# A change to a kernel

A Trainium2 kernel in raw Bass for eight cores. Each change is traced through the code before it is run; then its result is given, and at the end why.

## The inputs

The reference program's inputs, by name, type and shape, before any split over the cores:

~~~text
L0_attn_x: float32 [32, 512, 256]
L0_attn_ln_w: float32 [256]
L0_attn_ln_b: float32 [256]
L0_attn_w_xproj: float32 [256, 192]
L0_attn_w_dt: float32 [64, 256]
L0_attn_b_dt: float32 [256]
L0_attn_A_log: float32 [256, 64]
L0_attn_Dp: float32 [256]
L0_attn_w_out: float32 [256, 256]
L0_ffn_Win: float32 [256, 64]
L0_ffn_bin_: float32 [64]
L0_ffn_W1: float32 [64, 16]
L0_ffn_b1: float32 [64, 16]
L0_ffn_W2: float32 [64, 16]
L0_ffn_b2: float32 [64]
L0_ffn_Wout: float32 [64, 256]
L0_ffn_bout: float32 [256]
~~~

## The kernel

This version passes the check below. Parts that the changes do not touch are left out, as marked.

~~~python
import concourse.bass as bass
from concourse import mybir
from contextlib import ExitStack
F32 = mybir.dt.float32
BF16 = mybir.dt.bfloat16
ALU = mybir.AluOpType
ACT = mybir.ActivationFunctionType
AX = mybir.AxisListType
class Signal:
    def __init__(self, handle, per_tile, tiles):
        self.handle, self.per_tile, self.tiles = handle, per_tile, tiles
class Step:
    setup = None
    def __init__(self, r):
        self.r = r
    def of(self, signal, tile, count=None):
        per = signal.per_tile
        value = min(per * (self.r + tile) + (per if count is None else count), per * signal.tiles)
        return (signal.handle, value) if value > 0 else (self.setup.handle, 1)
def build(nc, x, per_row, x_proj, dt_proj, out_proj, bout, out, NS, M, INNER):
    TOKENS, D = x.shape
    P = 128
    H2 = D // P
    RANK = dt_proj.shape[0] - 1
    SEQ = 512
    TILES = TOKENS // P
    TC = 64
    CHUNKS = TOKENS // TC
    SEQ_TILES = SEQ // P
    G = 4
    QD = P // G
    QT = TC // G
    PARTS = 3 * H2
    TERMS = 3 * PARTS
    W = TC + 1
    UNITS = 8
    UC = P // UNITS
    NK = INNER // 2
    EPS = 1e-5
    WEIGHT_LOADS = 2
    LOAD_FIRST_DX = 4
    LEAD, LAG = 3, 2
    RING = 5
    C_RING = 4
    FIRST_STATS_X, STATS_X, NORM_X, TURN_X, SCALE_X = 0, (5, 6, 7), 2, 7, 8
    REST_U = 1
    PROJECT, B_REST, B_MIDDLE, B_LAST, SUM_DT, TAKE_T = 13, 13, 15, 15, 15, 15
    EXP_T, SUM_U, LN_U, RECIP_U, TURN_DX_FIRST, TURN_DX = 0, 1, 2, 3, 4, 9
    DX_REST, DELTA_FIRST = 9, 8
    FIRST_INPUTS = (15,15,15,15,15,15,15,15)
    Y_TURN, PLACE_C = 2, 4
    MIX, ADD_X = (13, 14), (13, 14, 15)
    LAST_Y_PARTS, LAST_Y_SUM = 2, (8, 11)
    LAST_Y, LAST_MIX, LAST_TILE = 4, 6, {7: (0, 1), 8: (2, 3), 10: (4, 5)}
    TURN_X1, COPY_X1, SUM_S, HIDDEN = 4, 4, 5, (5, 6, 7, 8)
    SUM_G, BIAS_G, SUM_F, ADD_X1 = (9, 10), 10, 12, 11
    assert H2 * NS == P and RANK + NS == P and H2 * M == P and UC * TC == 1024
    ctx = ExitStack()
    with ctx:
        def sb(name, shape, dt=F32):
            return ctx.enter_context(nc.sbuf_tensor(name, shape, dt))
        def sig(name, per_tile=1):
            return Signal(ctx.enter_context(nc.semaphore(name)), per_tile, TILES)
        delta_dram = nc.dram_tensor("delta_parts", (TILES, PARTS, P * P), BF16, kind="Internal").ap()
        dx_dram = nc.dram_tensor("dx_parts", (TILES, PARTS, P * P), BF16, kind="Internal").ap()
        b_dram = nc.dram_tensor("b_parts", (TILES, PARTS, P * P), BF16, kind="Internal").ap()
        a_dram = nc.dram_tensor("a_parts", (1, PARTS, P * P), BF16, kind="Internal").ap()
        state = sb("state", [P, 2, P, W])
        decay = sb("decay", [P, 4, UC, W])
        a_rows = sb("a_rows", [P, QD, P], BF16)
        b_rows = sb("b_rows", [P, 2, QT, P], BF16)
        delta_rows = sb("delta_rows", [P, 2, G, QD // 2, TC], BF16)
        dx_rows = sb("dx_rows", [P, 2, G, QT, P], BF16)
        c_cols = sb("c_cols", [P, 2, TC, 32])
        x_in = sb("x_in", [P, D])
        x_ln = sb("x_ln", [P, D])
        root_diag = sb("root_diag", [P, P])
        xn_t = sb("xn_t", [P, 2, H2, P])
        xd_t = sb("xd_t", [P, RING, H2, P])
        sp_t = sb("sp_t", [P, H2, P])
        sp_ln = sb("sp_ln", [P, H2, P])
        sp_e = sb("sp_e", [P, H2, P])
        sp_u = sb("sp_u", [P, H2, P])
        sp_c = sb("sp_c", [P, H2, P])
        sp_r = sb("sp_r", [P, H2, P])
        delta_parts = sb("delta_parts_sb", [P, 3, H2, P], BF16)
        dx_parts = sb("dx_parts_sb", [P, H2, 3, P], BF16)
        b_parts = sb("b_parts_sb", [P, 3, H2, P], BF16)
        dx_tok = sb("dx_tok", [P, H2, P])
        b_tok = sb("b_tok", [P, NS])
        c_t = sb("c_t", [P, C_RING, P])
        dtr_t = sb("dtr_t", [RANK + 1, P])
        y_tok = sb("y_tok", [P, P])
        z_t = sb("z_t", [P, H2, P])
        x_res = sb("x_res", [P, D])
        x1 = sb("x1", [P, D])
        x1_ln = sb("x1_ln", [P, D])
        x1_t = x1_ln[:, :].rearrange("p (h t) -> p h t", h=H2)
        hidden = sb("hidden", [P, NK, P])
        g_t = sb("g_t", [P, P])
        a_parts = hidden[:, 0:3, :].rearrange("p n t -> p (n t)").bitcast(BF16)\
                                   .rearrange("p (a h c) -> p a h c", a=3, h=H2)
        a_exp = hidden[:, 3, :].rearrange("p (h n) -> p h n", h=H2)
        y_out = sb("y_out", [P, D])
        stats = sb("stats", [P, 3, 6])
        moments = sb("moments", [P, 3, 2])
        rstd = sb("rstd", [P, 3, 2])
        wdt_sb = sb("wdt_sb", [RANK + 1, D])
        bout_sb = sb("bout_sb", [P, D])
        ident = sb("ident", [P, P])
        w2_diag = sb("w2_diag", [P, NK, M])
        g_bias = sb("g_bias", [P, 1])
        hidden_bias = sb("hidden_bias", [P, NK])
        def parts_of(packed, shapes):
            views, at = [], 0
            for a, b in shapes:
                views.append(packed[:, at:at + a * b].rearrange("p (a b) -> p a b", a=a))
                at += a * b
            assert at == packed.shape[1]
            return views
# ... lines 121 to 123 left out
        x_proj_sb = sb("x_proj_sb", list(x_proj.shape))
        wx_sb, = parts_of(x_proj_sb, ((H2, RANK + 2 * NS),))
        out_proj_sb = sb("out_proj_sb", list(out_proj.shape))
        wout_sb, win_sb, fout_sb = parts_of(out_proj_sb, ((H2, D), (H2, P), (1, D)))
        x_rec = sb("x_rec", [P, 1])
        minus_half = sb("minus_half", [P, 2])
        def ps(name, shape):
            return ctx.enter_context(nc.psum_tensor(name, shape, F32))
# ... lines 132 to 134 left out
        tr_ps = ps("tr_ps", [P, 512])
        proj_ps = ps("proj_ps", [P, 512])
        post_ps = ps("post_ps", [P, 512])
        (per_row_loaded, weights_loaded, ident_zeroed, ident_made, rows_zeroed, a_rows_zeroed, c_zeroed,
         setup_dve, setup_act, setup_done, a_split, a_written, a_loaded, ffn_setup, ffn_biased, diag_made,
         ffn_ready, late_weights) = (
            sig(name, 0) for name in (
                "per_row_loaded", "weights_loaded", "ident_zeroed", "ident_made", "rows_zeroed", "a_rows_zeroed",
                "c_zeroed", "setup_dve", "setup_act", "setup_done", "a_split", "a_written", "a_loaded", "ffn_setup",
                "ffn_biased", "diag_made", "ffn_ready", "late_weights"))
        exponent_filled = sig("exponent_filled", 16)
        decay_made = sig("decay_made", 16)
        input_filled = sig("input_filled", 16)
        input_placed = sig("input_placed", 16)
        first_placed = [sig(f"first_placed{p}", 0) for p in range(2)]
        scanned = sig("scanned", 16)
        carried = sig("carried", 4)
        c_placed = sig("c_placed", 4)
        y_summed = sig("y_summed", 2)
        y_copied = sig("y_copied", 2)
        y_turned = sig("y_turned", 2)
        z_made = sig("z_made", 2)
        b_written = sig("b_written", 64)
        delta_written = sig("delta_written", 32)
        dx_written = sig("dx_written", 64)
        delta_loaded = [sig(f"delta_loaded{h}", 128) for h in range(2)]
        rows_loaded = [sig(f"rows_loaded{k}", 128) for k in range(2)]
        x_loaded = sig("x_loaded", 16)
        stats_made = sig("stats_made", 5)
        rstd_made = sig("rstd_made")
        normed = sig("normed")
        root_placed = sig("root_placed")
        x_turned = sig("x_turned")
        x_scaled = sig("x_scaled", 4)
        projected = sig("projected")
        proj_copied = sig("proj_copied", 2)
        dt_summed = sig("dt_summed")
        t_taken = sig("t_taken", 2)
        e_made = sig("e_made")
        u_made = sig("u_made")
        ln_made = sig("ln_made")
        r_made = sig("r_made")
        softplus_steps = sig("softplus_steps", 5)
        delta_cast = sig("delta_cast")
        delta_rest = sig("delta_rest", 3)
        dx_turned = sig("dx_turned")
        dx_cast = sig("dx_cast")
        dx_rest = sig("dx_rest")
        dx_last = sig("dx_last", 2)
        b_cast = sig("b_cast", 2)
        b_rest = sig("b_rest")
        b_last = sig("b_last")
        res_loaded = sig("res_loaded", 16)
        mixed = sig("mixed")
        x1_steps = sig("x1_steps", 4)
        x1_normed = sig("x1_normed", 2)
        x1_biased = sig("x1_biased")
        x1_turned = sig("x1_turned")
        x1_copied = sig("x1_copied")
        s_summed = sig("s_summed")
        hidden_made = sig("hidden_made", NK)
        g_summed = sig("g_summed")
        g_made = sig("g_made")
        f_summed = sig("f_summed")
        out_made = sig("out_made")
        out_stored = sig("out_stored", 16)
        def is_tile(j):
            return 0 <= j < TILES
        def is_chunk(c):
            return 0 <= c < CHUNKS
        def slot_before(st, k, s):
            if s > 0:
                return st, k, s - 1
            return (st, 0, UNITS - 1) if k else (Step(st.r - 1), 1, UNITS - 1)
        def first_chunk(st, k):
            return 2 * st.r + k + 1 == 0
        def first_input_ps(s):
            return exponent_ps if s % 2 == 0 else input_ps
        def last_chunk(st, k):
            return 2 * st.r + k == CHUNKS - 1
        def exponent_of(st, k, s):
            return input_ps if last_chunk(st, k) and s % 2 else exponent_ps
        def first_units(st, slot):
            return [u for u in range(UNITS) if st.r == -1 and FIRST_INPUTS[u] == slot]
        def y_slot(st, k, after):
            return UNITS * k + after if st.r < TILES or k == 0 else LAST_Y + after // 2
        def mix_slot(st, h):
            return MIX[h] if st.r < TILES else LAST_MIX
        def post_of(st, tile):
            return post_ps if st.r + tile < TILES - 1 else input_ps[:, 512:]
        def x1_of(st, tile):
            return x1 if st.r + tile < TILES - 1 else x_in
        def run_finish(finish, st, slot):
            if st.r > TILES and slot in sum(LAST_TILE.values(), ()):
                return
            finish(st, slot)
            for s in LAST_TILE.get(slot, ()) if st.r == TILES else ():
                finish(Step(TILES + 1), s)
        def run_steps(step):
            for i in range(-LEAD, TILES + LAG):
                step(Step(i))
        def every_part_thrice(dram):
            return dram.unsqueeze(1).broadcast_to([PARTS, 3, dram.shape[1]])
        def all_parts_thrice(dram):
            return dram.unsqueeze(0).broadcast_to([3, PARTS, dram.shape[1]])
        def token_group(dram, g):
            return dram[:, g * 2 * QT * P:(g + 1) * 2 * QT * P].rearrange("r (q c) -> q r c", c=P)
        def normalise(eng, st, n, src, dst, signal, tile):
            eng.wait_ge(*st.of(signal, tile, 1))
            eng.tensor_scalar(dst[:, :], src[:, :], moments[:, n, 0:1], rstd[:, n, 1:2],
                              ALU.subtract, ALU.mult).then_inc(signal.handle, 1)
        OLD = LEAD - 1
        def softplus_rest_of_u(dve, st):
            dve.wait_ge(*st.of(u_made, OLD))
            dve.wait_ge(*st.of(softplus_steps, OLD - 1, 4))
            dve.scalar_tensor_tensor(sp_c[:, :, :], sp_u[:, :, :], -1.0, sp_e[:, :, :], ALU.add, ALU.subtract)\
               .then_inc(softplus_steps.handle, 1)
        def softplus_sum(eng, st):
            eng.wait_ge(*st.of(r_made, OLD))
            eng.wait_ge(*st.of(softplus_steps, OLD, 1))
            eng.tensor_tensor(sp_c[:, :, :], sp_c[:, :, :], sp_r[:, :, :], ALU.mult).then_inc(softplus_steps.handle, 1)
            eng.wait_ge(*st.of(softplus_steps, OLD, 2))
            eng.tensor_tensor(sp_c[:, :, :], sp_ln[:, :, :], sp_c[:, :, :], ALU.subtract)\
               .then_inc(softplus_steps.handle, 1)
            eng.wait_ge(*st.of(softplus_steps, OLD, 3))
            eng.tensor_tensor(sp_t[:, :, :], sp_t[:, :, :], sp_c[:, :, :], ALU.add).then_inc(softplus_steps.handle, 1)
            eng.wait_ge(*st.of(softplus_steps, OLD, 4))
            eng.tensor_tensor(sp_e[:, :, :], sp_t[:, :, :], xn_t[:, (st.r + OLD) % 2, :, :], ALU.mult)\
               .then_inc(softplus_steps.handle, 1)
        def rest_of_delta(eng, st):
            eng.wait_ge(*st.of(delta_cast, OLD))
            eng.wait_ge(*st.of(softplus_steps, OLD))
            eng.tensor_tensor(sp_t[:, :, :], sp_t[:, :, :], delta_parts[:, 0, :, :], ALU.subtract)\
               .then_inc(delta_rest.handle, 1)
            eng.wait_ge(*st.of(delta_rest, OLD, 1))
            eng.tensor_copy(delta_parts[:, 1, :, :], sp_t[:, :, :]).then_inc(delta_rest.handle, 1)
            eng.wait_ge(*st.of(delta_rest, OLD, 2))
            eng.tensor_tensor(delta_parts[:, 2, :, :], sp_t[:, :, :], delta_parts[:, 1, :, :], ALU.subtract)\
               .then_inc(delta_rest.handle, 1)
        def rest_of_dx(eng, st):
            eng.wait_ge(*st.of(dx_rest, OLD))
            eng.tensor_copy(dx_parts[:, :, 1, :], dx_tok[:, :, :]).then_inc(dx_last.handle, 1)
            eng.wait_ge(*st.of(dx_last, OLD, 1))
            eng.tensor_tensor(dx_parts[:, :, 2, :], dx_tok[:, :, :], dx_parts[:, :, 1, :], ALU.subtract)\
               .then_inc(dx_last.handle, 1)
        def first_of_all(st):
            return st.r + OLD == 0
        def dx_slot(st):
            return TURN_DX_FIRST if first_of_all(st) else TURN_DX
        def dx_in_psum():
            return proj_ps[:, 0:D].rearrange("p (h g q) -> p h q g", h=H2, g=G)
        def by_row_groups(tokens):
            return tokens.rearrange("p h (q g) -> p h q g", g=G)
        def b_in_psum():
            return proj_ps[:, P:P + NS]
        def both_blocks(a):
            return b_parts[:, a, :, :].rearrange("p h (b c) -> p (h b) c", c=NS)[:, 0:2 * H2:3, :]
        def load_dx(queue, st, k):
            if not is_chunk(2 * st.r + 2 + k):
                return
            queue.wait_ge(*st.of(dx_written, 1))
            queue.wait_ge(*st.of(input_filled, 0, 8 * k + 8))
            for g in range(G):
                lo = (2 * g + k) * QT * P
                queue.dma_start(dx_rows[32 * g:32 * g + TERMS, k, g, :, :].rearrange("p q c -> p (q c)"),
                             all_parts_thrice(dx_dram[st.r + 1, :, lo:lo + QT * P])
                             ).then_inc(rows_loaded[k].handle, 16)
        def write_dx(queue, st):
            queue.wait_ge(*st.of(dx_last, 2))
            for g in range(G):
                queue.dma_start(token_group(dx_dram[st.r + 2], g),
                             dx_parts[g:P:G, :, :, :].rearrange("p h a c -> p (h a) c")
                             ).then_inc(dx_written.handle, 16)
# ... lines 308 to 310 left out
        def _(sp):
# ... lines 312 to 314 left out
            def write_a():
                sp.wait_ge(a_split.handle, 1)
                for h in range(H2):
                    sp.dma_start(a_dram[:, 3 * h:3 * h + 3, :].rearrange("o a (p c) -> p (o a) c", c=P),
                                 a_parts[:, :, h, :]).then_inc(a_written.handle, 16)
            def load_a():
                sp.wait_ge(a_written.handle, 16 * H2)
                sp.wait_ge(a_rows_zeroed.handle, 1)
                for g in range(G):
                    sp.dma_start(a_rows[32 * g:32 * g + TERMS, :, :].rearrange("p q c -> p (q c)"),
                                 all_parts_thrice(a_dram[0, :, g * QD * P:(g + 1) * QD * P])
                                 ).then_inc(a_loaded.handle, 16)
            def load_delta(st, k, half):
                if not is_chunk(2 * st.r + k):
                    return
                sp.wait_ge(*st.of(exponent_filled, 0, 8 * (k - 1) + 4 * (half + 1)))
                for g in range(G):
                    lo = k * P * TC + (g * QD + half * (QD // 2)) * TC
                    sp.dma_start(delta_rows[32 * g:32 * g + TERMS, half, g, :, :].rearrange("p q t -> p (q t)"),
                                 every_part_thrice(delta_dram[st.r, :, lo:lo + QD // 2 * TC])
                                 ).then_inc(delta_loaded[half].handle, 16)
            def load_b(st, k):
                if not is_chunk(2 * st.r + 2 + k):
                    return
                sp.wait_ge(*st.of(b_written, 1))
                sp.wait_ge(*st.of(input_filled, 0, 8 * k + 8))
                for g in range(G):
                    lo = (2 * g + k) * QT * P
                    sp.dma_start(b_rows[32 * g:32 * g + TERMS, k, :, :].rearrange("p q c -> p (q c)"),
                                 every_part_thrice(b_dram[st.r + 1, :, lo:lo + QT * P])
                                 ).then_inc(rows_loaded[k].handle, 16)
            def write_b(st):
                sp.wait_ge(*st.of(b_last, 2))
                for g in range(G):
                    sp.dma_start(token_group(b_dram[st.r + 2], g),
                                 b_parts[g:P:G, :, :, :].rearrange("p a h c -> p (a h) c")
                                 ).then_inc(b_written.handle, 16)
            def write_delta(st):
                sp.wait_ge(*st.of(delta_rest, 2))
                for k in range(2):
                    sp.dma_start(
                        delta_dram[st.r + 2, :, k * P * TC:(k + 1) * P * TC].rearrange("r (p t) -> p r t", t=TC),
                        delta_parts[:, :, :, k * TC:(k + 1) * TC].rearrange("p a h t -> p (a h) t")
                    ).then_inc(delta_written.handle, 16)
            def load_x(tile):
                sp.dma_start(x_in[:, :], x[tile * P:(tile + 1) * P, :]).then_inc(x_loaded.handle, 16)
            def next_x(st):
                sp.wait_ge(*st.of(normed, LEAD))
                load_x(st.r + LEAD + 1)
# ... lines 364 to 406 left out
            first_steps()
            for i in range(TILES + LAG):
                step(Step(i))
            for written in (out_stored, b_written, delta_written, dx_written):
                sp.wait_ge(written.handle, written.per_tile * TILES)
        @block.tensor
        def _(pe):
            mm = pe.matmul
            pe.wait_ge(setup_done.handle, 1)
            def exponent(st, k, s):
                pe.wait_ge(*st.of(decay_made, 0, 8 * k + s - (1 if last_chunk(st, k) and s > 0 else 0)))
                if last_chunk(st, k) and s == 1:
                    pe.wait_ge(*st.of(input_placed, 0, UNITS))
                if st.r == 0 and k == 0 and s == 0:
                    pe.wait_ge(first_placed[0].handle, UNITS // 2)
                if s % 4 == 0:
                    pe.wait_ge(*st.of(delta_loaded[s // 4], 0, 64 * (k + 1)))
                for q in range(4 * s, 4 * s + 4):
                    last = mm(exponent_of(st, k, s)[:, (q % 4) * G * TC:(q % 4 + 1) * G * TC], a_rows[:, q, :],
                              delta_rows[:, s // 4, :, q % (QD // 2), :], start=True, stop=True)
                last.then_inc(exponent_filled.handle, 1)
            def scan_input(st, k, s):
# ... lines 429 to 439 left out
                for n in range(2):
                    q = 2 * s + n
                    last = mm(filled[:, n * 512:(n + 1) * 512], b_rows[:, kn, q, :],
                              dx_rows[:, kn, :, q, :], start=True, stop=True)
                last.then_inc(input_filled.handle, 1)
            def last_y_sum(st, part):
# ... lines 446 to 450 left out
                for q in range(QT):
                    for g in range(G):
                        t = QT * g + q
                        last = mm(input_ps[32 * g:32 * g + 32, ch], c_cols[:, 1, t, :], state[:, 1, ch, 1 + G * q + g],
                                  start=(q == 0), stop=(q == QT - 1))
                if part == LAST_Y_PARTS - 1:
                    last.then_inc(y_summed.handle, 1)
            def turn_y(st, k):
                pe.wait_ge(*st.of(y_copied, 0, k - 1))
                if k == 0:
                    pe.wait_ge(*st.of(t_taken, LEAD - 1))
                else:
                    pe.wait_ge(*st.of(x_scaled, LEAD))
                pe.transpose(tr_ps[:, 0:P], y_tok[:, :], ident[:, :]).then_inc(y_turned.handle, 1)
            def y_sum(st, k, s):
# ... lines 466 to 470 left out
                for n in range(2):
                    for g in range(G):
                        t = QT * g + 2 * s + n
                        last = mm(y_ps[32 * g:32 * g + 32, 0:P], c_cols[:, kp, t, :], state[:, kp, :, 1 + G * (2 * s + n) + g],
                                  start=(s == 0 and n == 0), stop=(s == UNITS - 1 and n == 1))
                if s == UNITS - 1:
                    last.then_inc(y_summed.handle, 1)
            def step(st):
# ... lines 479 to 481 left out
                if r == 1:
                    pe.wait_ge(late_weights.handle, 16 * WEIGHT_LOADS)
                if r == LAG:
                    pe.wait_ge(ffn_ready.handle, 1)
                for k in range(2):
# ... lines 487 to 504 left out
            def prepare(st, slot):
                r = st.r
                if slot == TURN_X and is_tile(r + LEAD):
# ... lines 508 to 513 left out
                    for h in range(H2):
                        last = mm(tr_ps[:, (2 + h) * P:(3 + h) * P], x_ln[:, h * P:(h + 1) * P], root_diag[:, :],
                                  start=True, stop=True)
                    last.then_inc(x_turned.handle, 1)
                if slot == PROJECT and is_tile(r + LEAD):
                    if r == -LEAD:
                        pe.wait_ge(weights_loaded.handle, 16 * WEIGHT_LOADS)
                    pe.wait_ge(*st.of(x_scaled, LEAD, H2))
                    pe.wait_ge(*st.of(dx_rest, LEAD - 1))
                    xn = xn_t[:, (r + LEAD) % 2, :, :]
                    for h in range(H2):
                        mm(proj_ps[:, 0:P], wx_sb[:, h, 0:RANK + NS], xn[:, h, :], start=(h == 0), stop=(h == H2 - 1))
                    for h in range(H2):
                        last = mm(b_in_psum(), xn[:, h, :], wx_sb[:, h, RANK + NS:RANK + 2 * NS],
                                  start=(h == 0), stop=(h == H2 - 1))
                    last.then_inc(projected.handle, 1)
                if slot == SUM_DT and is_tile(r + LEAD):
                    pe.wait_ge(*st.of(proj_copied, LEAD, 1))
                    pe.wait_ge(*st.of(z_made, 0, 0))
                    for h in range(H2):
                        last = mm(tr_ps[:, h * P:(h + 1) * P], wdt_sb[:, h * P:(h + 1) * P], dtr_t[:, :],
                                  start=True, stop=True)
                    last.then_inc(dt_summed.handle, 1)
                if is_tile(r + OLD) and slot == dx_slot(st):
                    pe.wait_ge(*st.of(softplus_steps, LEAD - 1))
                    pe.wait_ge(*st.of(proj_copied, LEAD - 1))
                    pe.wait_ge(*st.of(b_rest, LEAD - 1))
                    for h in range(H2):
                        last = pe.transpose(proj_ps[:, h * P:(h + 1) * P], sp_e[:, h, :], ident[:, :])
                    last.then_inc(dx_turned.handle, 1)
            def finish(st, slot):
                r = st.r
                for h in range(H2):
                    if slot == mix_slot(st, h) and is_tile(r - 1):
                        pe.wait_ge(*st.of(z_made, -1))
                        if r < TILES:
                            pe.wait_ge(*st.of(out_made, -2))
                        else:
                            pe.wait_ge(*st.of(decay_made, -1))
                        last = mm(post_of(st, -1)[:, 0:D], z_t[:, h, :], wout_sb[:, h, :],
                                  start=(h == 0), stop=(h == H2 - 1))
                        if h == H2 - 1:
                            last.then_inc(mixed.handle, 1)
                if not is_tile(r - 2):
                    return
                post = post_of(st, -2)
                if slot == TURN_X1:
                    pe.wait_ge(*st.of(x1_normed, -2))
                    for h in range(H2):
                        last = pe.transpose(post[:, h * P:(h + 1) * P], x1_ln[:, h * P:(h + 1) * P], ident[:, :])
                    last.then_inc(x1_turned.handle, 1)
                if slot == SUM_S:
                    pe.wait_ge(*st.of(x1_copied, -2))
                    for h in range(H2):
                        last = mm(post[:, 0:P], win_sb[:, h, :], x1_t[:, h, :], start=(h == 0), stop=(h == H2 - 1))
                    last.then_inc(s_summed.handle, 1)
                if slot in SUM_G:
                    part = NK // len(SUM_G)
                    at = SUM_G.index(slot) * part
                    pe.wait_ge(*st.of(hidden_made, -2))
                    for n in range(at, at + part):
                        half = n % 2
                        last = mm(post[half * M:(half + 1) * M, 2 * P:3 * P], w2_diag[:, n, :], hidden[:, n, :],
                                  start=(n < 2), stop=(n >= NK - 2))
                    if slot == SUM_G[-1]:
                        last.then_inc(g_summed.handle, 1)
                if slot == SUM_F:
                    pe.wait_ge(*st.of(g_made, -2))
                    mm(post[:, 0:D], g_t[:, :], fout_sb[:, 0, :], start=True, stop=True).then_inc(f_summed.handle, 1)
            run_steps(step)
        @block.scalar
        def _(act):
            act.dma_start(per_row_sb[:, :], per_row).then_inc(per_row_loaded.handle, 16)
            act.preload_act_table_set("natural_log_exp_and_others")
            act.wait_ge(per_row_loaded.handle, 16)
            act.activation(a_exp[:, :, :], A_log_sb, ACT.Exp).then_inc(setup_act.handle, 1)
            act.wait_ge(setup_done.handle, 1)
            act.wait_ge(weights_loaded.handle, 16 * WEIGHT_LOADS)
            act.dma_start(out_proj_sb[:, :], out_proj).then_inc(late_weights.handle, 16)
            act.dma_start(bout_sb[:, :], bout.to_broadcast([P, D])).then_inc(late_weights.handle, 16)
            def place_input(st, k, s, filled):
                act.wait_ge(*st.of(input_filled, 0, 8 * (k + 1) + s + 1))
                if s == UNITS - 1 and not first_chunk(st, k):
                    act.wait_ge(*st.of(carried, 0, 2 * k + 2))
                act.activation(state[:, (k + 1) % 2, :, 1 + 2 * G * s:1 + 2 * G * (s + 1)],
                               filled[:, :].rearrange("p (t d) -> p d t", t=2 * G),
                               ACT.Copy)\
                   .then_inc(first_placed[0].handle if first_chunk(st, k) else input_placed.handle, 1)
            def step(st):
                r = st.r
                for k in range(2):
                    for s in range(UNITS):
                        if is_chunk(2 * r + k):
                            act.wait_ge(*st.of(exponent_filled, 0, 8 * k + s + 1))
                            act.wait_ge(*st.of(scanned, 0, 8 * k + s + 1 - 4))
                            act.activation(decay[:, s % 4, :, 1:W],
                                           exponent_of(st, k, s)[:, :].rearrange("p (d t) -> p d t", t=TC),
                                           ACT.Exp).then_inc(decay_made.handle, 1)
                        before, kb, sb = slot_before(st, k, s)
                        if is_chunk(2 * before.r + kb + 1) and not first_chunk(before, kb):
                            place_input(before, kb, sb, input_ps)
                        slot = UNITS * k + s
                        for unit in first_units(st, slot):
                            if unit % 2 == 0:
                                place_input(st, 1, unit, first_input_ps(unit))
                        if slot == TAKE_T and is_tile(r + LEAD):
                            act.wait_ge(*st.of(dt_summed, LEAD))
                            act.wait_ge(*st.of(delta_rest, LEAD - 1))
                            for to, f in ((sp_ln, ACT.Abs), (sp_t, ACT.Relu)):
                                act.activation(to[:, :, :], tr_ps[:, 0:D].rearrange("p (h t) -> p h t", h=H2), f)\
                                   .then_inc(t_taken.handle, 1)
                        if slot == EXP_T and is_tile(r + LEAD - 1):
                            act.wait_ge(*st.of(t_taken, LEAD - 1))
                            act.wait_ge(*st.of(dx_turned, LEAD - 2))
                            act.activation(sp_e[:, :, :], sp_ln[:, :, :], ACT.Exp, scale=-1.0)\
                               .then_inc(e_made.handle, 1)
                        if slot == SUM_U and is_tile(r + LEAD - 1):
                            act.wait_ge(*st.of(e_made, LEAD - 1))
                            act.activation(sp_u[:, :, :], sp_e[:, :, :], ACT.Identity, bias=1.0)\
                               .then_inc(u_made.handle, 1)
                        if slot == LN_U and is_tile(r + LEAD - 1):
                            act.wait_ge(*st.of(u_made, LEAD - 1))
                            act.activation(sp_ln[:, :, :], sp_u[:, :, :], ACT.Ln).then_inc(ln_made.handle, 1)
                        if slot == RECIP_U and is_tile(r + LEAD - 1):
                            act.wait_ge(*st.of(ln_made, LEAD - 1))
                            act.activation(sp_r[:, :, :], sp_ln[:, :, :], ACT.Exp, scale=-1.0)\
                               .then_inc(r_made.handle, 1)
                        if s == PLACE_C:
                            place_c(st, k)
                        prepare(st, slot)
                        run_finish(feed_forward, st, slot)
            def place_c(st, k):
                if not is_chunk(2 * st.r + k):
                    return
                act.wait_ge(c_zeroed.handle, 1)
                act.wait_ge(*st.of(y_summed, 0, k - 1))
                act.wait_ge(*st.of(proj_copied, 0))
                for h in range(H2):
                    rows = slice(h * NS, (h + 1) * NS)
                    dst = c_cols[rows, k, :, :].rearrange("p (g q) c -> p g (q c)", g=G)
                    act.activation(dst[:, :, h:h + 34 * (QT - 1) + 1:34],
                                   c_t[RANK:P, st.r % C_RING, k * TC:(k + 1) * TC].rearrange("p (q g) -> p g q", g=G),
                                   ACT.Copy).then_inc(c_placed.handle, 1)
            def prepare(st, slot):
# ... lines 658 to 685 left out
                if slot == PROJECT:
                    act.wait_ge(*st.of(projected, LEAD))
                    act.activation(dtr_t[0:RANK, :], proj_ps[0:RANK, 0:P], ACT.Copy).then_inc(proj_copied.handle, 1)
                    act.wait_ge(*st.of(c_placed, LEAD - C_RING))
                    act.activation(c_t[RANK:P, (st.r + LEAD) % C_RING, :], proj_ps[RANK:P, 0:P], ACT.Copy)\
                       .then_inc(proj_copied.handle, 1)
                    act.wait_ge(*st.of(b_written, LEAD - 1))
# ... lines 693 to 698 left out
            def feed_forward(st, slot):
                if not is_tile(st.r - 2):
                    return
                post = post_of(st, -2)
                if slot == COPY_X1:
                    act.wait_ge(*st.of(x1_turned, -2))
                    act.activation(x1_t[:, :, :], post[:, 0:D].rearrange("p (h t) -> p h t", h=H2), ACT.Copy)\
                       .then_inc(x1_copied.handle, 1)
                if slot == BIAS_G:
                    act.wait_ge(*st.of(g_summed, -2))
                    act.activation(g_t[:, :], post[:, 2 * P:3 * P], ACT.Identity, bias=g_bias[:, 0:1])\
                       .then_inc(g_made.handle, 1)
                if slot not in HIDDEN:
# ... lines 712 to 718 left out
                for n in range(at, at + part):
                    act.activation(hidden[:, n, :], post[:, 0:P], ACT.Relu, bias=hidden_bias[:, n:n + 1],
                                   scale=by_pair[:, 0, n:n + 1]).then_inc(hidden_made.handle, 1)
            run_steps(step)
        @block.vector
        def _(dve):
            def made(signal):
                count = [0]
                def then(op):
                    count[0] += 1
                    op.then_inc(signal.handle, 1)
                    dve.wait_ge(signal.handle, count[0])
                return then
            then = made(setup_dve)
            dve.memset(hidden[:, 0:3, :], 0.0)
            dve.memset(b_parts[:, :, :, :].rearrange("p a h c -> p (a h c)").bitcast(F32), 0.0)
            dve.memset(dtr_t[RANK:RANK + 1, :], 1.0)
            dve.memset(g_bias[M:P, :], 0.0)
            then(dve.memset(minus_half[:, :], -0.5))
# ... lines 738 to 741 left out
            def split_a():
                dve.wait_ge(setup_act.handle, 1)
                rest = a_exp[:, :, :]
                then(dve.tensor_scalar(rest, rest, -1.0, None, ALU.mult))
                for a in range(3):
                    for h in range(H2):
                        part = a_parts[:, a, h, h * NS:(h + 1) * NS]
                        then(dve.tensor_copy(part, a_exp[:, h, :]))
                        if a < 2:
                            then(dve.tensor_tensor(a_exp[:, h, :], a_exp[:, h, :], part, ALU.subtract))
                dve.engine_nop().then_inc(a_split.handle, 1)
            def ffn_constants():
                then = made(ffn_setup)
                then(dve.tensor_scalar(hidden_bias[:, :], by_pair[:, 0, :], b2_bin[:, 0, 1:2], None, ALU.mult))
                then(dve.tensor_tensor(hidden_bias[:, :], hidden_bias[:, :], by_pair[:, 1, :], ALU.add))
                then(dve.tensor_copy(g_bias[0:M, :], b2_bin[0:M, 0, 0:1]))
                dve.engine_nop().then_inc(ffn_biased.handle, 1)
            def step(st):
                r = st.r
                for k in range(2):
                    for s in range(UNITS):
# ... lines 763 to 765 left out
                        if is_chunk(2 * r + k):
# ... lines 767 to 774 left out
                            dve.tensor_tensor_scan(stretch, decay[:, s % 4, :, :].rearrange("p d t -> p (d t)"),
                                                   stretch, 0.0, ALU.mult, ALU.add).then_inc(scanned.handle, 1)
                        for c in range(2):
                            if UNITS * k + s == y_slot(st, c, Y_TURN + 1) and is_chunk(2 * r + c - 2):
# ... lines 779 to 783 left out
            def copy_y(st, k):
                dve.wait_ge(*st.of(y_summed, 0, k - 1))
                dve.wait_ge(*st.of(y_turned, 0, k - 2))
                sums = y_ps if 2 * st.r + k - 2 < CHUNKS - 1 else input_ps
                dve.tensor_copy(y_tok[:, :].rearrange("p (g q) -> p g q", g=G),
                                sums[:, 0:P].rearrange("p (q g) -> p g q", g=G)).then_inc(y_copied.handle, 1)
            def place_first(s):
                dve.wait_ge(input_filled.handle, s + 1)
                dve.tensor_copy(state[:, 0, :, 1 + 2 * G * s:1 + 2 * G * (s + 1)],
                                first_input_ps(s)[:, :].rearrange("p (t d) -> p d t", t=2 * G)
                                ).then_inc(first_placed[1].handle, 1)
            def make_z(st, k):
                dve.wait_ge(*st.of(y_turned, 0, k - 1))
                dve.wait_ge(*st.of(mixed, -2))
                tokens = slice(k * TC, (k + 1) * TC)
                dve.tensor_tensor(z_t[:, :, tokens].rearrange("p h (q g) -> p h q g", g=G),
                                  tr_ps[:, 0:P].rearrange("p (g q h) -> p h q g", g=G, h=H2),
                                  xd_t[:, (st.r - 1) % RING, :, tokens].rearrange("p h (q g) -> p h q g", g=G),
                                  ALU.add).then_inc(z_made.handle, 1)
            def prepare(st, slot):
                r = st.r
# ... lines 805 to 833 left out
                    dve.scalar_tensor_tensor(x_ln[:, :], x_in[:, :], moments[:, 0, 0:1],
                                             rstd[:, 1, 0:1].broadcast_to([P, D]), ALU.subtract, ALU.mult)\
                       .then_inc(normed.handle, 1)
                if slot == (B_REST if r >= 0 else PROJECT):
                    dve.wait_ge(*st.of(b_cast, LEAD, 1))
                    dve.wait_ge(*st.of(b_last, LEAD - 1))
                    dve.tensor_tensor(b_tok[:, :], b_in_psum(), b_parts[:, 0, 0, 0:NS], ALU.subtract)\
                       .then_inc(b_rest.handle, 1)
                if slot == (B_LAST if r >= 0 else PROJECT + 1):
                    dve.wait_ge(*st.of(b_cast, LEAD))
                    dve.wait_ge(*st.of(b_rest, LEAD))
                    dve.tensor_tensor(both_blocks(2), b_tok[:, :].unsqueeze(1).broadcast_to([P, H2, NS]),
                                      both_blocks(1), ALU.subtract).then_inc(b_last.handle, 1)
            def stats_of_x(st, tile, part):
                if part == 0:
                    dve.wait_ge(*st.of(x_loaded, tile))
                    dve.bn_stats(stats[:, 0, :], x_in[:, :]).then_inc(stats_made.handle, 1)
                if part == 1:
                    dve.wait_ge(*st.of(stats_made, tile, 1))
                    dve.bn_aggr(moments[:, 0, :], stats[:, 0, :]).then_inc(stats_made.handle, 1)
                    dve.wait_ge(*st.of(stats_made, tile, 2))
                    dve.tensor_scalar(rstd[:, 0, 0:1], moments[:, 0, 1:2], EPS, None, ALU.add)\
                       .then_inc(stats_made.handle, 1)
                if part == 2:
                    dve.wait_ge(*st.of(stats_made, tile, 3))
                    dve.reciprocal(x_rec[:, :], rstd[:, 0, 0:1]).then_inc(stats_made.handle, 1)
                    dve.wait_ge(*st.of(stats_made, tile, 4))
                    dve.tensor_scalar(rstd[:, 0, 1:2], x_rec[:, :], moments[:, 0, 1:2], EPS, ALU.mult, ALU.add)\
                       .then_inc(stats_made.handle, 1)
            def add_x(st, part):
                if part == 0:
                    dve.wait_ge(*st.of(mixed, -1))
                    dve.wait_ge(*st.of(res_loaded, -1))
                    dve.tensor_tensor(x1_of(st, -1)[:, :], post_of(st, -1)[:, 0:D], x_res[:, :], ALU.add)\
                       .then_inc(x1_steps.handle, 1)
                if part == 1:
                    dve.wait_ge(*st.of(x1_steps, -1, 1))
                    dve.bn_stats(stats[:, 2, :], x1_of(st, -1)[:, :]).then_inc(x1_steps.handle, 1)
                if part == 2:
                    dve.wait_ge(*st.of(x1_steps, -1, 2))
                    dve.bn_aggr(moments[:, 2, :], stats[:, 2, :]).then_inc(x1_steps.handle, 1)
                    dve.wait_ge(*st.of(x1_steps, -1, 3))
                    dve.tensor_scalar(rstd[:, 2, 0:1], moments[:, 2, 1:2], EPS, None, ALU.add)\
                       .then_inc(x1_steps.handle, 1)
            def finish(st, slot):
                r = st.r
                for part in range(3):
                    if slot == (ADD_X[part] if r < TILES else LAST_MIX) and is_tile(r - 1):
                        add_x(st, part)
                if not is_tile(r - 2):
                    return
                post, x1_tile = post_of(st, -2), x1_of(st, -2)
                if slot == 0 and r >= TILES:
                    normalise(dve, st, 2, x1_tile, x1_ln, x1_normed, -2)
                if slot == ADD_X1:
                    dve.wait_ge(*st.of(f_summed, -2))
                    dve.wait_ge(*st.of(x1_biased, -2))
                    dve.wait_ge(*st.of(out_stored, -3))
                    dve.tensor_tensor(y_out[:, :], post[:, 0:D], x1_tile[:, :], ALU.add).then_inc(out_made.handle, 1)
            run_steps(step)
        @block.gpsimd
        def _(pool):
            pool.memset(ident[:, :], 0.0).then_inc(ident_zeroed.handle, 1)
            pool.wait_ge(ident_zeroed.handle, 1)
            pool.affine_select(out=ident[:, :], in_=ident[:, :], compare_op=ALU.not_equal, fill=1.0, base=0,
                               pattern=[[-1, P]], channel_multiplier=1).then_inc(ident_made.handle, 1)
            for half in range(2):
                pool.memset(state[:, 0, 64 * half:64 * (half + 1), 0], 0.0).then_inc(carried.handle, 1)
            pool.memset(decay[:, :, :, 0], 0.0)
            pool.memset(b_rows[:, :, :, :].rearrange("p k q c -> p (k q c)").bitcast(F32), 0.0)
            pool.wait_ge(setup_done.handle, 1)
            def carry(st, k, half):
                c = 2 * st.r + k
                if not (is_chunk(c) and is_chunk(c + 1)):
                    return
                ch = slice(64 * half, 64 * (half + 1))
                pool.wait_ge(*st.of(scanned, 0, 8 * k + 4 * (half + 1)))
                dst = state[:, (k + 1) % 2, ch, 0]
                if k == 1 and st.r % SEQ_TILES == SEQ_TILES - 1:
                    pool.memset(dst, 0.0).then_inc(carried.handle, 1)
                else:
                    pool.tensor_copy(dst, state[:, k, ch, W - 1]).then_inc(carried.handle, 1)
            def w2_diagonals():
                last = w2_diag[:, NK - 1, :]
                pool.tensor_tensor(last, ident[:, 0:M], ident[:, M:2 * M], ALU.add).then_inc(diag_made.handle, 1)
                pool.wait_ge(diag_made.handle, 1)
                for n in range(NK):
                    op = pool.tensor_scalar(w2_diag[:, n, :], last, by_pair[:, 2, n:n + 1], None, ALU.mult)
                op.then_inc(ffn_ready.handle, 1)
            def zero(z, signal):
                z = z.bitcast(F32)
                for at in range(0, z.shape[1], 1024):
                    last = pool.memset(z[:, at:at + 1024], 0.0)
                last.then_inc(signal.handle, 1)
            def root_of_x(st, tile):
                pool.wait_ge(*st.of(stats_made, tile))
                pool.tensor_tensor(rstd[:, 1, :], rstd[:, 0, :], minus_half[:, :], ALU.pow)\
                    .then_inc(rstd_made.handle, 1)
                pool.wait_ge(*st.of(rstd_made, tile))
                pool.wait_ge(*st.of(x_turned, tile - 1))
                pool.tensor_scalar(root_diag[:, :], ident[:, :], rstd[:, 1, 1:2], None, ALU.mult)\
                    .then_inc(root_placed.handle, 1)
            def step(st):
                r = st.r
                new = is_tile(r + LEAD)
                old = is_tile(r + LEAD - 1) and r + LEAD - 1 > 0
                if is_tile(r - 2):
                    pool.wait_ge(*st.of(x1_steps, -2))
                    pool.wait_ge(*st.of(s_summed, -3))
                    pool.tensor_tensor(rstd[:, 2, 1:2], rstd[:, 2, 0:1], minus_half[:, 0:1], ALU.pow)\
                        .then_inc(x1_normed.handle, 1)
                    if r < TILES:
                        normalise(pool, st, 2, x1, x1_ln, x1_normed, -2)
                if new and r <= 0:
                    root_of_x(st, LEAD)
                if r == -LEAD:
                    zero(dx_rows[:, :, :, :, :].rearrange("p k g q c -> p (k g q c)"), rows_zeroed)
                if r == -LEAD + 1:
                    zero(delta_rows[:, :, :, :, :].rearrange("p k g q t -> p (k g q t)"), rows_zeroed)
                    for k in range(2):
                        for at in range(0, TC, TC // 2):
                            last = pool.memset(c_cols[:, k, at:at + TC // 2, :], 0.0)
                    last.then_inc(c_zeroed.handle, 1)
                    w2_diagonals()
                if old and r >= 0:
                    softplus_sum(pool, st)
                carry(st, 0, 0)
                if old:
                    rest_of_delta(pool, st)
                carry(st, 0, 1)
                if r == LAG:
                    pool.wait_ge(late_weights.handle, 16 * WEIGHT_LOADS)
                if is_tile(r - 2):
                    pool.wait_ge(*st.of(x1_normed, -2))
                    x1_tile = x1_of(st, -2)
                    pool.tensor_tensor(x1_tile[:, :], x1_tile[:, :], bout_sb[:, :], ALU.add)\
                        .then_inc(x1_biased.handle, 1)
                if old:
                    rest_of_dx(pool, st)
                carry(st, 1, 0)
                if r >= 0 and is_tile(r + LEAD + 1):
                    root_of_x(st, LEAD + 1)
                carry(st, 1, 1)
            run_steps(step)
def kernel(L0_attn_x, L0_attn_ln_w, L0_attn_ln_b, L0_attn_w_xproj, L0_attn_w_dt, L0_attn_b_dt, L0_attn_A_log,
           L0_attn_Dp, L0_attn_w_out, L0_ffn_Win, L0_ffn_bin_, L0_ffn_W1, L0_ffn_b1, L0_ffn_W2, L0_ffn_b2,
           L0_ffn_Wout, L0_ffn_bout):
    import numpy as np
    import concourse.bacc as bacc
    from concourse.bass_utils import run_bass_kernel_spmd
    def halves(v):
        return np.asarray(v).reshape(2, 128).T
    def inner_pairs(v):
        m, inner = v.shape
        return np.asarray(v).reshape(m, inner // 2, 2).transpose(2, 0, 1)
    x = np.asarray(L0_attn_x)
    cores = 8
    A_log, W1, b1, W2 = (np.asarray(v) for v in (L0_attn_A_log, L0_ffn_W1, L0_ffn_b1, L0_ffn_W2))
    (D, NS), (M, INNER), RANK = A_log.shape, W2.shape, np.asarray(L0_attn_w_dt).shape[0]
    def by_rows(w):
        w = np.asarray(w)
        return w.reshape(2, 128, -1).transpose(1, 0, 2).reshape(128, -1)
    def twice(w):
        return np.concatenate([w, w])
    def doubled(w):
        w = np.asarray(w).reshape(2, 128, 1, -1).transpose(1, 0, 2, 3)
        return np.concatenate([w, w], axis=2).reshape(128, -1)
    w_xproj = np.asarray(L0_attn_w_xproj)
    column = lambda v: np.asarray(v).reshape(-1, 1)
    per_row = np.concatenate(
        [by_rows(A_log), halves(L0_attn_ln_w), halves(L0_attn_ln_b), halves(L0_attn_Dp)]
        + [inner_pairs(v).reshape(2 * M, -1) for v in (W1, b1, W2)]
        + [twice(inner_pairs(v).transpose(1, 0, 2).reshape(M, INNER)) for v in (b1, W2)]
        + [twice(column(L0_ffn_b2)), twice(column(L0_ffn_bin_))], axis=1)
    weights = {
        "per_row": per_row,
        "x_proj": by_rows(np.concatenate([w_xproj[:, :RANK], w_xproj[:, RANK + NS:], w_xproj[:, RANK:RANK + NS]],
                                         axis=1)),
        "dt_proj": np.concatenate([np.asarray(L0_attn_w_dt), np.asarray(L0_attn_b_dt).reshape(1, -1)]),
        "out_proj": np.concatenate([by_rows(L0_attn_w_out), doubled(L0_ffn_Win),
                                    twice(np.asarray(L0_ffn_Wout))], axis=1),
        "bout": np.asarray(L0_ffn_bout).reshape(1, -1),
    }
    weights = {f"in_{name}": np.ascontiguousarray(v) for name, v in weights.items()}
    x_cores = np.ascontiguousarray(x.reshape(cores, -1, x.shape[-1]))
    inputs = [{"in_x": x_cores[c], **weights} for c in range(cores)]
    nc = bacc.Bacc("TRN2", target_bir_lowering=False, num_devices=1)
    args = [nc.dram_tensor(name, v.shape, mybir.dt.from_np(v.dtype), kind="ExternalInput").ap()
            for name, v in inputs[0].items()]
    args.append(nc.dram_tensor("out", x_cores[0].shape, F32, kind="ExternalOutput").ap())
    build(nc, *args, NS=NS, M=M, INNER=INNER)
    result = run_bass_kernel_spmd(nc, inputs, core_ids=list(range(cores)))
    return np.concatenate([result.results[c]["out"] for c in range(cores)]).reshape(x.shape)
~~~

## The check

Each version is built for the chip and then run in the instruction-level simulator with its race detector on. The run must end, and the outputs must be finite and agree with the reference within bounds. A version can fail by a data race, a semaphore race, a deadlock, NaN or inf, wrong values, a read of memory that it has not written, or a refusal by the build. The simulator fills memory that was never written with NaN and refuses most reads of bytes that still belong to an earlier tile.

## Change 1, to the kernel above

~~~diff
--- before.py
+++ after.py
@@ -49,11 +49,11 @@
     DX_REST, DELTA_FIRST = 9, 8
     FIRST_INPUTS = (15,15,15,15,15,15,15,15)
     Y_TURN, PLACE_C = 2, 4
-    MIX, ADD_X = (13, 14), (13, 14, 15)
+    MIX, ADD_X = (14,14), (14,14,15)
     LAST_Y_PARTS, LAST_Y_SUM = 2, (8, 11)
     LAST_Y, LAST_MIX, LAST_TILE = 4, 6, {7: (0, 1), 8: (2, 3), 10: (4, 5)}
     TURN_X1, COPY_X1, SUM_S, HIDDEN = 4, 4, 5, (5, 6, 7, 8)
-    SUM_G, BIAS_G, SUM_F, ADD_X1 = (9, 10), 10, 12, 11
+    SUM_G, BIAS_G, SUM_F, ADD_X1 = (9, 10), 10, 12, 12
     assert H2 * NS == P and RANK + NS == P and H2 * M == P and UC * TC == 1024
     ctx = ExitStack()
     with ctx:
@@ -188,7 +188,6 @@
         mixed = sig("mixed")
         x1_steps = sig("x1_steps", 4)
         x1_normed = sig("x1_normed", 2)
-        x1_biased = sig("x1_biased")
         x1_turned = sig("x1_turned")
         x1_copied = sig("x1_copied")
         s_summed = sig("s_summed")
@@ -579,7 +578,9 @@
                         last.then_inc(g_summed.handle, 1)
                 if slot == SUM_F:
                     pe.wait_ge(*st.of(g_made, -2))
-                    mm(post[:, 0:D], g_t[:, :], fout_sb[:, 0, :], start=True, stop=True).then_inc(f_summed.handle, 1)
+                    mm(post[:, 0:D], g_t[:, :], fout_sb[:, 0, :], start=True, stop=False)
+                    mm(post[:, 0:D], dtr_t[RANK:RANK + 1, :], bout_sb[RANK:RANK + 1, :], start=False, stop=True)\
+                        .then_inc(f_summed.handle, 1)
             run_steps(step)
         @block.scalar
         def _(act):
@@ -590,7 +591,7 @@
             act.wait_ge(setup_done.handle, 1)
             act.wait_ge(weights_loaded.handle, 16 * WEIGHT_LOADS)
             act.dma_start(out_proj_sb[:, :], out_proj).then_inc(late_weights.handle, 16)
-            act.dma_start(bout_sb[:, :], bout.to_broadcast([P, D])).then_inc(late_weights.handle, 16)
+            act.dma_start(bout_sb[RANK:RANK + 1, :], bout).then_inc(late_weights.handle, 16)
             def place_input(st, k, s, filled):
                 act.wait_ge(*st.of(input_filled, 0, 8 * (k + 1) + s + 1))
                 if s == UNITS - 1 and not first_chunk(st, k):
@@ -887,7 +888,6 @@
                     normalise(dve, st, 2, x1_tile, x1_ln, x1_normed, -2)
                 if slot == ADD_X1:
                     dve.wait_ge(*st.of(f_summed, -2))
-                    dve.wait_ge(*st.of(x1_biased, -2))
                     dve.wait_ge(*st.of(out_stored, -3))
                     dve.tensor_tensor(y_out[:, :], post[:, 0:D], x1_tile[:, :], ALU.add).then_inc(out_made.handle, 1)
             run_steps(step)
@@ -961,13 +961,6 @@
                 if old:
                     rest_of_delta(pool, st)
                 carry(st, 0, 1)
-                if r == LAG:
-                    pool.wait_ge(late_weights.handle, 16 * WEIGHT_LOADS)
-                if is_tile(r - 2):
-                    pool.wait_ge(*st.of(x1_normed, -2))
-                    x1_tile = x1_of(st, -2)
-                    pool.tensor_tensor(x1_tile[:, :], x1_tile[:, :], bout_sb[:, :], ALU.add)\
-                        .then_inc(x1_biased.handle, 1)
                 if old:
                     rest_of_dx(pool, st)
                 carry(st, 1, 0)
~~~

### Trace

1. The diff, hunk by hunk.
 - Constants: `MIX` (13,14) to (14,14), `ADD_X` (13,14,15) to (14,14,15), `ADD_X1` 11 to 12. These move PE and DVE work on post_ps, x1 and y_out.
 - Semaphore `x1_biased` removed.
 - `SUM_F`: one matmul becomes two, the second from dtr_t row RANK and bout_sb row RANK, into `post[:, 0:D]`. `f_summed` moves to the second.
 - ACT DMA: fills only `bout_sb[RANK:RANK+1, :]` instead of all rows.
 - DVE `ADD_X1`: the wait on `x1_biased` goes.
 - Pool: the `late_weights` wait, the `x1_normed` wait and the in-place bias add on x1 go.

2. Shapes of the new matmul. `by_rows` and `halves` reshape to 2 × 128, so D = 256 and H2 = 2. `H2 * NS == P` gives NS = 64, and RANK = 64. dtr_t is [65, 128], so `dtr_t[64:65, :]` is one partition of 128 columns. `bout_sb[64:65, :]` is one partition of 256 columns. The output is 128 × 256 fp32, 1024 bytes, inside one 2 KiB bank. Both operands start at partition 64, a row-tile start the Trainium skill allows (0/32/64/96). Contraction length 1 gives 1.0 · bout[c] for each token. The operands are legal.

3. Who writes those bytes first? Row 64 of dtr_t comes from `dve.memset(dtr_t[RANK:RANK + 1, :], 1.0)` in setup. PE starts with `pe.wait_ge(setup_done.handle, 1)`, and `SUM_DT` already consumes all 65 rows as the dt bias row. Row 64 of bout_sb comes from the new DMA; source and destination are both [1, 256]. It adds 16 to `late_weights`, out_proj adds 16, and PE at r == 1 waits for 16 · 2 = 32, the full total of both DMAs. The first `SUM_F` is at r = 2. Nothing else in the printed code reads bout_sb, so its other 127 unwritten rows stay unread.

4. Does ACT's write of `dtr_t[0:RANK, :]` collide with the new PE read? The partitions are disjoint, 0 to 63 against 64. Order exists even at whole-tensor granularity. In step r ACT writes at slot 13 after `projected`, incremented by a PE matmul of slot 13 that follows the slot 12 `SUM_F`; matmuls complete in program order. In the other direction, PE waits `proj_copied` at `SUM_DT`, slot 15 of step r-1, before slot 12 of step r. For r + 3 ≥ TILES there is no write at all.

5. Accumulation. The first matmul has start=True, which clears the bank's bits over all four quadrants and sets columns 0 to 255. The second has start=False on the same partitions and columns, so it adds. The two are adjacent in one branch, so nothing clears bits between them. `g` was at columns 256 to 383 and was consumed before `g_made`. The result is g·Wout + bout, then plus x1: the old sum in another fp32 order.

6. Is there a row-tile conflict within the bank? The Trainium skill warns of two writes from different row tiles of one tiling mode in one bank × quadrant. The first matmul contracts over 128 rows and occupies the whole array height; the second may be a small tile at row 64. They are not two sibling tiles of one mode. How the simulator treats a change of mode is not stated, so a small doubt remains. The next write to this bank, the mix, waits `out_made`, so no other tile is in flight beside it.

7. x1 after the removal. For tile t = r-2, x1 was written by `add_x` part 0 in step r-1 and `dve.wait_ge(*st.of(x1_steps, -1, 1))` followed it on DVE, so the `ADD_X1` read is fenced. LN statistics and normalisation used unbiased x1 before, and still do.

8. Can `add_x` at slot 14 overwrite x1 while Pool's `normalise` still reads it? The old fence was `x1_biased`. DVE at slot 12 waits `f_summed`; that follows `g_made`, `g_summed`, `hidden_made`, `s_summed`, `x1_copied`, `x1_turned`, and PE's `x1_normed` wait for both increments. The second is Pool's normalise itself, so its reads of x1, moments and rstd are complete. The reader `ADD_X1` is fenced too: mixed(-1) is reached only after PE waits out_made(-2).

9. Pool's removed waits. The next Pool step writes `rstd[:, 2, 1:2]` and then x1_ln. Before that it waits `s_summed, -3`, which implies the previous tile was normalised, turned, copied and summed. At r = TILES + 1 the previous normalise was on DVE, and the same wait covers it. The removed `late_weights` wait protected only bout_sb on Pool; w2_diag and ident arrive otherwise.

10. Can the slots deadlock? In a middle step, DVE runs its slot 12 scan, then blocks on `f_summed` from PE slot 12, which needs ACT's slot 10 `BIAS_G`. ACT's decay at slot 10 needs 7 scans of the step, issued earlier by DVE. Formerly DVE blocked at slot 11 on that same PE event, so DVE now gets further before blocking. PE at slot 14 waits z_made(-1) and out_made(-2); `ADD_X1` is at DVE slot 12. DVE at slot 14 waits mixed from PE slot 14, where it used to wait from slot 13. No DVE instruction before that wait is seen to need later PE work. Parts of both `step` bodies and SP's order are left out, so this rests on the printed waits.

11. First and last trips. At r = 1, out_made(-2) gives 1 · (1-2) + 1 = 0, so the setup handle is waited for. Both h matmuls run at slot 14, h = 0 with start and h = 1 with the increment; the accumulation is unchanged. DVE runs parts 0 and 1 at slot 14, part 1 behind `x1_steps` count 1, and part 2 at 15. At r = TILES, mix and add_x use `LAST_MIX` = 6, untouched. Tile TILES-1 uses x_in and `input_ps[:, 512:]`; its `SUM_F` and `ADD_X1` run at slot 12 of step TILES+1, outside the skipped slots 0 to 5. The bias reaches it the same way.

12. SP stores y_out after `out_made`, and `out_stored, -3` still precedes the next y_out write. Printed users of `x1_biased` are one signal, one wait and one increment, and all three go.

13. Weighing. No fault is certain or seen as possible in the printed lines. The riskiest access is the K = 1 matmul at partition 64, closed by `pe.wait_ge(late_weights.handle, 16 * WEIGHT_LOADS)`, `setup_done` and the adjacent start=True write. The removed fence on x1 is replaced by the f_summed and out_made chain. The forecast is a pass, with remaining doubt on row-tile treatment and unseen slot order.

Verdict before the run: it passes the check (chance of passing: 84 in 100).

### Result

The version passed the check. It also gave the right result on a Trainium2 chip.

## Why change 1 passed

A near version failed with a data race:

~~~text
PsumBankConflict: PSUM bank conflict (core 0): Activation READ(post_ps) and the earlier PE WRITE(post_ps) both use PSUM bank 7, partitions 0-31, and nothing orders them: the earlier instruction is PE instruction #627 and engine Activation is only synchronized with PE instructions through #626.
Prior Instruction I-1917 :  PE Matmult out=[dt.float32@post_ps_set:[[512, 128], [1, 256]]] in=[dt.float32@bout_sb_set+16384:[[256, 1], [1, 256]], dt.float32@dtr_t_set+8192:[[128, 1], [1, 128]]] start_tensor_calc=True stop_tensor_calc=False tile_size=(32, 128) tile_position=(64, 0) 
[cut]
~~~

From that version to this one:

~~~diff
--- before.py
+++ after.py
@@ -50,9 +50,9 @@
     FIRST_INPUTS = (15,15,15,15,15,15,15,15)
     Y_TURN, PLACE_C = 2, 4
-    MIX, ADD_X = (13, 14), (13, 14, 15)
+    MIX, ADD_X = (14,14), (14,14,15)
     LAST_Y_PARTS, LAST_Y_SUM = 2, (8, 11)
     LAST_Y, LAST_MIX, LAST_TILE = 4, 6, {7: (0, 1), 8: (2, 3), 10: (4, 5)}
     TURN_X1, COPY_X1, SUM_S, HIDDEN = 4, 4, 5, (5, 6, 7, 8)
-    SUM_G, BIAS_G, SUM_F, ADD_X1 = (9, 10), 10, 12, 11
+    SUM_G, BIAS_G, SUM_F, ADD_X1 = (9, 10), 10, 12, 12
     assert H2 * NS == P and RANK + NS == P and H2 * M == P and UC * TC == 1024
     ctx = ExitStack()
@@ -577,8 +577,9 @@
                     if slot == SUM_G[-1]:
                         last.then_inc(g_summed.handle, 1)
-                        mm(post[:, 0:D], dtr_t[RANK:RANK + 1, :], bout_sb[RANK:RANK + 1, :], start=True, stop=False)
                 if slot == SUM_F:
                     pe.wait_ge(*st.of(g_made, -2))
-                    mm(post[:, 0:D], g_t[:, :], fout_sb[:, 0, :], start=False, stop=True).then_inc(f_summed.handle, 1)
+                    mm(post[:, 0:D], g_t[:, :], fout_sb[:, 0, :], start=True, stop=False)
+                    mm(post[:, 0:D], dtr_t[RANK:RANK + 1, :], bout_sb[RANK:RANK + 1, :], start=False, stop=True)\
+                        .then_inc(f_summed.handle, 1)
             run_steps(step)
         @block.scalar
~~~

The near version broke at the bank shared by the bias sum and `g`. `BIAS_G` makes ACT read `post[:, 2 * P:3 * P]`, and the two new matmuls write `post[:, 0:D]`. The columns, 256 to 383 and 0 to 255, are disjoint, but the bank is the same. The Trainium skill states that a TensorE write and a ScalarE read of one bank and quadrant collide even at different columns. The detector applies that rule too.

The deciding line is `pe.wait_ge(*st.of(g_made, -2))`. ACT raises `g_made` when its read completes, and both matmuls are issued after that wait. The first has `start=True`, so it clears the bank's bits. The second adds onto it, and only it raises `f_summed`, for which DVE waits.

The near version issued the bias matmul right after `last.then_inc(g_summed.handle, 1)`, before the `g_made` wait. ACT was released by `g_summed`, raised by the matmul issued just before the bias matmul, hence PE #626, and nothing ordered its read against PE #627. The message names #627 as the `bout_sb`/`dtr_t` matmul writing `post_ps`, bank 7, partitions 0-31, against an Activation read of `post_ps`; it does not print which ACT instruction, but the read that ACT makes after `g_summed` is `BIAS_G`. The kernel before the change had one matmul there, after the same wait.

The trace in hindsight. The forecast was right. Steps 5 and 6 decided it: `g` in columns 256 to 383 is consumed before `g_made`, then the adjacent start and add. Step 5 treated this as data use and did not name the ACT read as a bank conflict, though the ordering it cites closes that too. The 7 scans of step 10 and the 0 of step 11 recount correctly. Step 10 rested on left-out `step` bodies, and step 4 assumed the slot order inside PE's `step`. The result settles the doubt in step 6: the full-height matmul followed by the row-64 tile in one bank passed the check and gave the right result on the chip. The message shows that tile as `tile_size=(32, 128) tile_position=(64, 0)`.

To carry over. When a matmul is added to a PSUM bank and quadrant that another engine reads at other columns, and it comes after the increment that releases the reader, check that it is issued after the wait for that read's completion, and not merely after that increment.
